# A change to a kernel

A Trainium2 kernel in raw Bass. Each change is traced through the code before it is run; then its result is given, and at the end why.

## The inputs

From the reference program:

~~~python
kernel_name = 'mk_macaron_d1_jaxref_r4_378d84'
~~~

The reference program's inputs, by name, type and shape:

~~~text
L0_attn_x: float32 [4, 1024, 256]
L0_attn_log_dt: float32 [256]
L0_attn_log_A_real: float32 [256, 32]
L0_attn_A_imag: float32 [256, 32]
L0_attn_C_real: float32 [256, 32]
L0_attn_C_imag: float32 [256, 32]
L0_attn_W: float32 [256, 256]
L0_attn_b: float32 [256]
L0_ffn_w1_w: float32 [1024, 256]
L0_ffn_w1_s: float32 [1024]
L0_ffn_w2_w: float32 [1024, 256]
L0_ffn_w2_s: float32 [1024]
L0_ffn_h1_w: float32 [1024, 1024]
L0_ffn_h1_s: float32 [1024]
L0_ffn_h2_w: float32 [1024, 1024]
L0_ffn_h2_s: float32 [1024]
L0_ffn_w3_w: float32 [256, 1024]
L0_ffn_w3_s: float32 [256]
~~~

## The kernel

This version passes the check below. Parts that the changes do not touch are left out, as marked.

~~~python
from contextlib import ExitStack
import concourse.bass as bass
import numpy as np
from concourse import mybir
ALU = mybir.AluOpType
ACT = mybir.ActivationFunctionType
F32 = mybir.dt.float32
F32R = mybir.dt.float32r
I32 = mybir.dt.int32
AX_X = mybir.AxisListType.X
P = 128
B, L, D, N2, HID = 4, 1024, 256, 32, 1024
TOK = L // 2
TILES = 2 * B
ALL = 2 * TILES
J = TOK // P
KD = D // P
KH = HID // P
# ... lines 19 to 34 stand in the diff
AHEAD = 4
PER_U = 3 * KH
ACT_SLOTS = 3
# ... lines 38 to 47 stand in the diff
def shape_constants():
    i = np.arange(P)
    two = np.pi * np.outer(2 * i + 1, i) / 256
# ... lines 51 to 53 left out
    tables = np.stack([c2, s2, c2.T, s2.T, np.cos(four), np.sin(four)], 1)
# ... lines 55 to 57 left out
    ci = c.copy()
    ci[0, 0] = 0.0
    cd, sd = c[:, 0].copy(), s[:, 0].copy()
    cd[0], sd[0] = 0.0, 0.5 / L
    s = s * np.array([-1.0 if b in NEG else 1.0 for b in FREQ])
    is_re = ((i % 64) < 32).astype(float)
# ... lines 64 to 78 stand in the diff
    return T * KH + m + 1
# ... lines 80 to 84 left out
    return (T - 4) // 2 if T in (6, 8, 10, 12) else None
# ... lines 86 to 95 stand in the diff
        return 11, 12
    if second_of(T):
# ... lines 98 to 115 stand in the diff
        for k in range(PER_U):
            if k == norm2_at(T)[0]:
                calls.append(("second", T - 1))
# ... lines 119 to 122 left out
def build(nc, a, out):
    ctx = ExitStack()
    with ctx:
        def sem(name):
            return ctx.enter_context(nc.semaphore(name))
        def scratch(name, shape):
            return nc.dram_tensor(name, shape, F32, kind="Internal").ap()
        x1_d, x2_d = scratch("x1_d", (TILES * TOK, D)), scratch("x2_d", (TILES * TOK, D))
# ... lines 131 to 136 stand in the diff
        size = lambda shape: 4 * int(np.prod(shape[1:]))
        def zone(start, *tensors):
            made = []
            for name, shape, *dt in tensors:
                made.append(nc.alloc_sbuf_tensor_at(name, shape, dt[0] if dt else F32, offset=base + start))
                start += (size(shape) + 31) // 32 * 32
            assert start <= arena_bytes - 32, (start, arena_bytes)
            return (*made, start)
# ... lines 145 to 147 left out
        raws, _ = zone(0, ("raws", [P, WEIGHTS]))
        assert _ == W0
        scales, s3, ident, flip, small, single, flag, expo, stats, mv, vare, rstd, X0 = zone(
# ... lines 151 to 155 left out
        hid_a_hi, hid_a_lo, hid_b_hi, hid_b_lo, xin, act_o, gz, Z0 = zone(
# ... lines 157 to 159 left out
        HB = X0 + 2 * 4 * KH * TOK
        zf, low, _ = zone(HB, ("zf", [P, KD, TOK]), ("low", [P, CHUNK], I32))
# ... lines 162 to 164 left out
        zb, wb, fb, tt, ks, tables, _ = zone(
            Z0, ("zb", [P, 8, D]), ("wb", [P, 8, D]), ("fb", [P, 8, D]), ("tt", [P, 4, D]),
            ("ks", [P, 2, 4, D]), ("tables", [P, 6, P]))
        TAB0 = Z0 + 4 * D * (8 + 8 + 8 + 4 + 8)
# ... lines 169 to 184 stand in the diff
        s_placed, s_raw_d, s_raw, s_scales, s_ahead = (sem(n) for n in (
# ... lines 186 to 195 stand in the diff
            "s_zt", "s_zhi", "s_zlo", "s_u", "s_act", "s_gate", "s_ghi", "s_glo", "s_hi", "s_split", "s_o", "s_upd",
            "s_x"))
        s_zb, s_dv, s_r4, s_rb, s_ef, s_cpe, s_xe, s_ei, s_sce, s_uvp = (sem(n) for n in (
            "s_zb", "s_dv", "s_r4", "s_rb", "s_ef", "s_cpe", "s_xe", "s_ei", "s_sce", "s_uvp"))
        s_of, s_cpo, s_ab, s_oi, s_sco, s_inv, s_yt, s_tr, s_g, s_pj, s_x2, s_x2st = (sem(n) for n in (
            "s_of", "s_cpo", "s_ab", "s_oi", "s_sco", "s_inv", "s_yt", "s_tr", "s_g", "s_pj", "s_x2", "s_x2st"))
        s_prod, s_pre, s_preo, s_wt, s_xc, s_bias = (sem(n) for n in (
            "s_prod", "s_pre", "s_preo", "s_wt", "s_xc", "s_bias"))
        s_mir, s_l1k, s_turn, s_kfin = (sem(n) for n in ("s_mir", "s_l1k", "s_turn", "s_kfin"))
# ... lines 205 to 207 left out
        def bank(i, n=1):
            return ps[:, i:i + n, :].rearrange("p a b -> p (a b)")
# ... lines 210 to 215 left out
        def place(c):
            at = c * CHUNK
            for t in (w1, w2, h1, h2, w3):
                flat = t[:, :, :].rearrange("p k n -> p (k n)")
                n = flat.shape[1]
# ... lines 221 to 228 stand in the diff
                for c in range(first, last):
                    sp.dma_start(raws[:, chunk(c)], a["weights"][:, chunk(c)]).then_inc(s_w[c], 16)
            sp.dma_start(gz[:, :, :], rows(a["x"], 0)).then_inc(s_xg, 16)
            sp.dma_start(ident[:, :], a["ident"]).then_inc(s_ident, 16)
            sp.dma_start(scales[:, :, :], a["scales"]).then_inc(s_scales, 16)
            load_weights(0, 2)
            sp.dma_start(s3[:, :], a["w3_s"]).then_inc(s_const, 16)
# ... lines 236 to 244 stand in the diff
                sp.dma_start(w_d, a["weights"]).then_inc(s_raw_d, 16)
# ... lines 246 to 248 left out
                at = 0
                for t in (w1, w2, h1, h2, w3):
                    flat = t[:, :, :].rearrange("p k n -> p (k n)")
                    sp.dma_start(flat.bitcast(F32), w_d[:, at:at + flat.shape[1]]).then_inc(s_raw, 16)
# ... lines 253 to 285 left out
            def load_batch(c):
# ... lines 287 to 291 left out
                for g in range(2):
                    sp.dma_start(zb[:, g * J:(g + 1) * J], rows(z2_d, 2 * (c - 1) + g)).then_inc(s_zb, 16)
            def store_batch(c):
# ... lines 295 to 300 stand in the diff
                    store_batch(second_of(T - 1))
                if T:
                    store_x(T - 1)
                if T == 5:
# ... lines 305 to 312 stand in the diff
                    load_residual(T)
# ... lines 314 to 319 left out
                elif second:
# ... lines 321 to 324 left out
                    sp.wait_ge(s_inv, second)
                    sp.dma_start(wt, a["proj"]).then_inc(s_wt, 16)
                    sp.dma_start(bias, a["bias"]).then_inc(s_wt, 16)
                    sp.wait_ge(s_yt, second)
                    for g in range(2):
                        sp.dma_start(wb[:, g * J:(g + 1) * J], rows(x1_d, 2 * (second - 1) + g)).then_inc(s_xc, 16)
                    if T <= TILES:
                        load_residual(T)
                    if second < B:
# ... lines 334 to 339 stand in the diff
        def _(pool):
            G = nc.gpsimd
            G.memset(ones[:, :], 1.0)
            G.memset(expo[:, :], -0.5).then_inc(s_one, 1)
            pool.wait_ge(s_one, 1)
            def inverse_root(which, tile):
                n = NORMS[which, tile]
                pool.wait_ge(s_stat, n + 1)
                G.tensor_tensor(rstd[:, :], vare[:, :], expo[:, :], ALU.pow).then_inc(s_rstd, 1)
            def norms(T):
                if norm2_at(T)[0] >= 0:
# ... lines 351 to 433 stand in the diff
                    inverse_root("first", T + 1)
                    pool.wait_ge(s_xc, 32 * second)
                    pool.wait_ge(s_wt, 32 * second)
                    for g in range(2):
                        half = wb[:, g * J:(g + 1) * J]
# ... lines 439 to 449 left out
        def _(act):
            A = nc.scalar.activation
            def hidden(T, k, func, scale):
# ... lines 453 to 461 left out
                A(act_o[:, k % ACT_SLOTS], bank(source), func, scale=scale).then_inc(s_act, 1)
            def load_table(func):
                A(warm[:, :], scales[:, 0, 0:1], func)
            def gated_high(T, m):
                act.wait_ge(s_gate, at_gate(T, m))
                A(hid_a_hi[:, m], gated[:, m % 2], ACT.Copy).then_inc(s_ghi, 1)
            def z_high(T):
# ... lines 469 to 501 stand in the diff
            def copy_odd(c):
                act.wait_ge(s_of, c + 1)
                A(tt[:, 0:2], units(5), ACT.Copy)
                A(tt[:, 2:4], units(6), ACT.Copy).then_inc(s_cpo, 1)
# ... lines 506 to 523 left out
            def finish_taps(i):
                act.wait_ge(s_turn, i + 1)
                if i:
                    A(ks[:, i % 2, 0], ks[:, i % 2, 3], ACT.Copy)
# ... lines 528 to 538 stand in the diff
                    if k == 19:
                        copy_odd(0)
                    for i, after in enumerate((16, 16, 18, 19, 23, 23)):
# ... lines 542 to 558 left out
            for T in range(ALL):
# ... lines 560 to 567 left out
# ... lines 568 to 578 stand in the diff
# ... lines 579 to 585 left out
        def _(dve):
            V = nc.vector
            steps = [0]
            def step(ins):
                ins.then_inc(s_step, 1)
                steps[0] += 1
                dve.wait_ge(s_step, steps[0])
            dv = [0]
            def mark(ins):
                ins.then_inc(s_dv, 1)
                dv[0] += 1
            def marked():
# ... lines 598 to 696 stand in the diff
# ... lines 697 to 710 left out
            def norms(T, k):
                if k == norm2_at(T)[0]:
                    norm_begin(xin, "second", T - 1)
                if k == norm2_at(T)[1]:
                    dve.wait_ge(s_xst, 16 * T)
                    norm_end(xin, "second", T - 1, s_z2)
                if k == norm1_at(T)[0] and T + 1 < ALL:
                    dve.wait_ge(s_xg, 16 * (T + 2))
# ... lines 719 to 753 stand in the diff
# ... lines 754 to 763 left out
            def fold_again():
                marked()
                pairs = wb[:, :, :].rearrange("p (t h j) d -> p t h (j d)", t=2, h=2)
                half = lambda i: zb[:, 4 * i:4 * i + 4].rearrange("p (t j) d -> p t (j d)", t=2)
# ... lines 768 to 1026 left out
            for T in range(ALL):
# ... lines 1028 to 1038 left out
                if T == 0:
# ... lines 1040 to 1043 left out
                    V.tensor_copy(flag[0:1, :], ps[0:1, 4, 0:1]).then_inc(s_flag, 1)
# ... lines 1045 to 1051 stand in the diff
                    z_low(T + 1)
# ... lines 1053 to 1069 left out
        def _(pe):
# ... lines 1071 to 1078 left out
            def product(o, weight, cols, act_, n, dt, after=None):
                for k in range(n):
                    if after:
                        after(k)
                    for i, part in enumerate(act_):
                        last = MM(o, weight[:, k, cols].bitcast(dt), part[:, k].bitcast(dt),
                                  start=(k == 0 and i == 0), stop=(k == n - 1 and i == len(act_) - 1))
                return last
# ... lines 1087 to 1127 left out
            def hidden_end(k, done):
                weight, cols, (hi, lo) = of_hidden(k)
                MM(bank(k % 4), weight[:, KH - 1, cols], lo[:, KH - 1], start=False, stop=True).then_inc(done, 1)
            def layer_three(T, dt):
                pe.wait_ge(s_act, at_u(T, PER_U - 1))
                for j in range(J):
                    o = ps[:, 2 + j // 2, (j % 2) * D:(j % 2 + 1) * D]
                    for k in range(KH):
                        if j == 0:
                            pe.wait_ge(s_split, at_split(T, 2 * KH + k))
                        for i, part in enumerate((hid_a_hi, hid_a_lo)):
# ... lines 1139 to 1161 stand in the diff
            def quarters(o, sine, cosine, x, done):
                MM(ps[:, o, 0:D], tables[:, sine], x[0], start=True, stop=True)
# ... lines 1164 to 1232 left out
            def feed_forward(dt, made):
                for T in range(ALL):
# ... lines 1235 to 1237 left out
                            layer_one(T, m, dt)
# ... lines 1239 to 1245 stand in the diff
                        pe.wait_ge(s_act, at_u(T, PER_U - 3))
# ... lines 1247 to 1275 left out
def spectrum_at(i):
# ... lines 1277 to 1283 stand in the diff
    import concourse.bacc as _bacc
# ... lines 1285 to 1312 left out
~~~

## The check

Each version is built for the chip and then run in the instruction-level simulator with its race detector on. The run must end, and the outputs must be finite and agree with the reference within bounds. A version can fail by a data race, a semaphore race, a deadlock, NaN or inf, wrong values, a read of memory that it has not written, or a refusal by the build. The simulator fills memory that was never written with NaN and refuses most reads of bytes that still belong to an earlier tile.

## Change 1, to the kernel above

~~~diff
--- before.py
+++ after.py
@@ -19,16 +19,16 @@
 EPS = 1e-5
 MAGIC = 1.5 * 2.0 ** 23
 TWO_PI_DOWN = float(np.nextafter(np.float32(2 * np.pi), np.float32(0)))
+PI_DOWN = TWO_PI_DOWN / 2
 INV_TWO_PI = float(1 / (2 * np.pi))
 LOG2E, LN2_HI, LN2_LO = 1.4426950408889634, 0.693359375, -2.12194440e-4
 A8 = L // P
-CH = 8
-SUBS = P // CH
-HALFP = P // 2
-DBL = 7
-SEEDS = DBL + 3
+SEEDS = 10
 EXPS = SEEDS // 2
-KPAR = 2 * A8 + 1 + DBL
+NV, NU = 8, 4
+PIECE = 16
+PIECES = P // PIECE
+SPAN = NU * NV
 CHUNK = 2048
 WEIGHTS = (2 * KD + 2 * KH) * HID + KH * D
 N_CHUNKS = WEIGHTS // CHUNK
@@ -38,10 +38,9 @@
 FREQ = (0, 4, 2, 6, 1, 5, 3, 7)
 NEG = (3, 6, 7)
 C_C, C_S, C_NCI, C_CD, C_SD = 0, 8, 16, 24, 25
-C_PH = 26
-C_MRE, C_MIM = 27, 29
-C_C4, C_S4, C_CA, C_SA = 31, 32, 33, 35
-N_SMALL = 37
+C_M, C_N, C_H, C_RE, C_IM, C_NRE = 26, 27, 28, 30, 31, 32
+C_C4, C_S4, C_CA, C_SA = 33, 34, 35, 37
+N_SMALL = 39
 def groups():
     i = np.arange(P)
     return [i, 255 - i, 511 - i, 256 + i, 1023 - i, 768 + i, 512 + i, 767 - i]
@@ -64,15 +63,11 @@
     half = i // 64
     quarter = np.pi * (2 * i + 1) / 1024
     eighth = [np.pi * (2 * n + 1) / 2048 for n in (i, 255 - i)]
-    cols = [c, s, -ci, cd[:, None], sd[:, None], 0.25 * is_re[:, None],
-            np.stack([2.0 * is_re * (half == h) for h in (0, 1)], 1),
-            np.stack([-2.0 * (1 - is_re) * (half == h) for h in (0, 1)], 1),
+    cols = [c, s, -ci, cd[:, None], sd[:, None],
+            np.stack([2.0 * is_re, -2.0 * (1 - is_re), half == 0, half == 1, is_re, 1 - is_re, -is_re], 1),
             np.cos(quarter)[:, None], np.sin(quarter)[:, None],
             np.stack([np.cos(e) for e in eighth], 1), np.stack([np.sin(e) for e in eighth], 1)]
-    return {"tables": tables, "small": np.concatenate(cols, 1), "taps": np.broadcast_to(np.arange(P), (P, P)),
-            "taps8": np.broadcast_to(P * np.arange(A8), (P, A8)), "ident": np.eye(P), "flip": np.eye(P)[::-1]}
-def seed_at(k):
-    return k // 2 + EXPS * (k % 2)
+    return {"tables": tables, "small": np.concatenate(cols, 1), "ident": np.eye(P), "flip": np.eye(P)[::-1]}
 def at_u(T, k):
     return T * PER_U + k + 1
 def at_gate(T, m):
@@ -86,10 +81,10 @@
 def norm1_at(T):
     if T == 0:
         return 13, 14
-    if T == 1:
-        return 13, 15
-    if T in (2, 3):
-        return 15, 17
+    if T in (1, 2):
+        return 13, 14
+    if T == 3:
+        return 17, 18
     if T == 4:
         return 19, 20
     if first_of(T):
@@ -98,18 +93,18 @@
         return 13, 14
     return 12, 13
 def norm2_at(T):
-    if T == 1:
+    if T in (1, 2):
         return 11, 12
-    if T in (2, 3):
-        return 11, 13
+    if T == 3:
+        return 12, 13
     if T == 4:
         return 18, 19
     if first_of(T):
         return (19, 20) if T <= TILES else (-1, -1)
     return (20, 21) if 4 < T <= TILES else (-1, -1)
-def turned_at(T):
-    return {1: {20: 0, 22: 1}, 2: {8 + 2 * i: 2 + i for i in range(8)},
-            3: {8 + 2 * i: 10 + i for i in range(6)}}.get(T, {})
+MADE = {(2, 17): 0, (2, 19): 1, (2, 21): 2, (3, 8): 3, (3, 9): 4, (3, 10): 5, (3, 11): 6, (3, 14): 7}
+MASKED = {(2, 18): 0, (2, 20): 1, (2, 22): 2, (3, 9): 3, (3, 10): 4, (3, 11): 5, (3, 12): 6, (3, 15): 7}
+MULTIPLIED = {(2, 20): 0, (2, 22): 1, (3, 8): 2, (3, 11): 3, (3, 12): 4, (3, 13): 5, (3, 14): 6, (3, 17): 7}
 def norm_calls():
     calls = [("first", 0)]
     for T in range(ALL):
@@ -131,6 +126,7 @@
         z2_d = scratch("z2_d", (TILES * TOK, D))
         w_d = scratch("w_d", (P, WEIGHTS))
         k_d = scratch("k_d", (P, 8, 4, D))
+        t_d = scratch("t_d", (P, 8 * D))
         arena_bytes = (nc.sbuf_usable_end - nc.sbuf_base - 64) // 32 * 32
         arena = ctx.enter_context(nc.sbuf_tensor("arena", [P, arena_bytes // 4], F32))
         base = (nc.sbuf_base - arena_bytes + 31) // 32 * 32
@@ -169,16 +165,21 @@
         C2F, S2F, C2T, S2T, C4, S4 = range(6)
         ga = fb[:, :, :].rearrange("p u d -> p (u d)").rearrange("p (k t) -> p k t", k=KD)
         wt, bias = tt[:, 0:KD], tt[:, KD]
-        par, taps, _ = zone(TAB0, ("par", [P, 5, P]), ("taps", [P, P]))
-        kp, K1 = zone(Z0, ("kp", [P, P, KPAR]))
+        par, _ = zone(TAB0, ("par", [P, 5, P]))
         tmp, ea, ek, er, et, _ = zone(
-            K1, ("tmp", [P, 21, P]), ("ea", [P, SEEDS, P]), ("ek", [P, EXPS, P]), ("er", [P, EXPS, P]),
+            Z0, ("tmp", [P, 21, P]), ("ea", [P, SEEDS, P]), ("ek", [P, EXPS, P]), ("er", [P, EXPS, P]),
             ("et", [P, EXPS, P]))
-        tap8, taps8, _ = zone(K1 + 4 * P * (21 + SEEDS), ("tap8", [P, 4, HALFP, A8]), ("taps8", [P, A8]))
+        vre, vim, ure, uim, ZS = zone(
+            Z0, ("vre", [P, 2, P, NV]), ("vim", [P, 2, P, NV]), ("ure", [P, 2, P, NU]), ("uim", [P, 2, P, NU]))
+        assert _ <= ZS
+        sn, cs, x12, _ = zone(ZS, ("sn", [P, SEEDS, P]), ("cs", [P, SEEDS, P]), ("x12", [P, 2, P]))
         assert _ <= TAB0
-        ph, dec, table, _ = zone(K1, ("ph", [P, 2, CH, P]), ("dec", [P, CH, P]), ("table", [P, 2, CH, P]))
-        assert _ <= TAB0 - 4 * D * 4
-        kt = zb[:, :, :].rearrange("p u d -> p (u d)").rearrange("p (i j a) -> p i j a", j=2, a=A8)
+        xt, et1, et2, _ = zone(ZS, ("xt", [P, 2, P, NU]), ("et1", [P, P, NU]), ("et2", [P, P, NU]))
+        gm, tab, gr, pt, _ = zone(ZS, ("gm", [P, PIECE, 2, SPAN]), ("tab", [P, 2, PIECE, SPAN]),
+                                  ("gr", [P, PIECE, SPAN]), ("pt", [P, PIECE, SPAN]))
+        assert _ <= TAB0
+        ct, _ = zone(TAB0, ("ct", [P, 2, P, 3]))
+        kt = zb[:, :, :].rearrange("p u d -> p (u d)").rearrange("p (g r j a) -> p g r j a", g=4, j=2, a=A8)
         ps = ctx.enter_context(nc.psum_tensor("ps", [P, 8, 512], F32))
         s_w = [sem(f"s_w{c}") for c in range(N_CHUNKS)]
         s_ident, s_const, s_par, s_taps, s_tab = (sem(n) for n in ("s_ident", "s_const", "s_par", "s_taps", "s_tab"))
@@ -186,10 +187,9 @@
             "s_placed", "s_raw_d", "s_raw", "s_scales", "s_ahead"))
         s_one, s_low, s_wmax, s_wsum, s_flag, s_s3 = (sem(n) for n in (
             "s_one", "s_low", "s_wmax", "s_wsum", "s_flag", "s_s3"))
-        s_step, s_arg, s_fun, s_seeds, s_pstep, s_arg8, s_sin8, s_coef, s_kp, s_prep = (sem(n) for n in (
-            "s_step", "s_arg", "s_fun", "s_seeds", "s_pstep", "s_arg8", "s_sin8", "s_coef", "s_kp", "s_prep"))
-        s_phase, s_dbl, s_rnd, s_red, s_sin, s_table, s_tap, s_kt = (sem(n) for n in (
-            "s_phase", "s_dbl", "s_rnd", "s_red", "s_sin", "s_table", "s_tap", "s_kt"))
+        s_step, s_arg, s_fun, s_seed, s_copied, s_units, s_tabled, s_turned, s_factor, s_masked = (sem(n) for n in (
+            "s_step", "s_arg", "s_fun", "s_seed", "s_copied", "s_units", "s_tabled", "s_turned", "s_factor", "s_masked"))
+        s_tap, s_kev, s_kd, s_kt = (sem(n) for n in ("s_tap", "s_kev", "s_kd", "s_kt"))
         s_xg, s_xr, s_xst, s_z2st = (sem(n) for n in ("s_xg", "s_xr", "s_xst", "s_z2st"))
         s_bn, s_mv, s_stat, s_rstd, s_z, s_z2 = (sem(n) for n in ("s_bn", "s_mv", "s_stat", "s_rstd", "s_z", "s_z2"))
         s_zt, s_zhi, s_zlo, s_u, s_act, s_gate, s_ghi, s_glo, s_hi, s_split, s_o, s_upd, s_x = (sem(n) for n in (
@@ -221,8 +221,6 @@
                 if at < n:
                     return flat[:, at:at + CHUNK]
                 at -= n
-        turns = kp[:, :, 2 * A8]
-        coefficients = ((tmp[:, 19], tmp[:, 20]), (tmp[:, 2], tmp[:, 3]))
         @block.sync
         def _(sp):
             def load_weights(first, last):
@@ -236,9 +234,7 @@
             sp.dma_start(small[:, :], a["small"]).then_inc(s_const, 16)
             load_weights(2, N_CHUNKS)
             sp.dma_start(par[:, :, :], a["s4d"]).then_inc(s_par, 16)
-            sp.dma_start(taps8[:, :], a["taps8"]).then_inc(s_par, 16)
             sp.dma_start(xin[:, :, :], rows(a["x"], 0)).then_inc(s_xr, 16)
-            sp.dma_start(taps[:, :], a["taps"]).then_inc(s_taps, 16)
             sp.dma_start(flip[:, :], a["flip"]).then_inc(s_taps, 16)
             sp.wait_ge(s_flag, 1)
             with sp.If(sp.value_load(flag[0:1, 0:1], min_val=0, max_val=0xFFF * P) != 0):
@@ -295,6 +291,14 @@
                 sp.wait_ge(s_x2, c)
                 for g in range(2):
                     sp.dma_start(rows(x2_d, 2 * (c - 1) + g), wb[:, g * J:(g + 1) * J]).then_inc(s_x2st, 16)
+            def turn_taps():
+                sp.wait_ge(s_kev, 1)
+                sp.dma_start(t_d, wb[:, :, :].rearrange("p u d -> p (u d)")).then_inc(s_kd, 16)
+                sp.wait_ge(s_kd, 16)
+                by_block = t_d.rearrange("(g t) (b f) -> b t g f", g=4, b=4)
+                for b in range(4):
+                    home = zb[32 * b:32 * b + 32].rearrange("t u d -> t (u d)").rearrange("t (g f) -> t g f", g=4)
+                    sp.dma_start(home, by_block[b]).then_inc(s_kt, 16)
             for T in range(ALL):
                 first, second = first_of(T), second_of(T)
                 if second_of(T - 1):
@@ -305,8 +309,7 @@
                     load_batch(1)
                 load_next(T)
                 if T == 4:
-                    sp.wait_ge(s_phase, SUBS)
-                    sp.wait_ge(s_prep, 1)
+                    sp.wait_ge(s_tabled, 1)
                     sp.dma_start(tables[:, :, :], a["tables"]).then_inc(s_tab, 16)
                     for i in range(4):
                         store_taps(i)
@@ -334,6 +337,8 @@
                         load_batch(second + 1)
                 else:
                     load_residual(T)
+                if T == 3:
+                    turn_taps()
             store_x(ALL - 1)
             sp.wait_ge(s_xst, 16 * ALL)
         @block.gpsimd
@@ -351,83 +356,15 @@
                     inverse_root("second", T - 1)
                 if T + 1 < ALL:
                     inverse_root("first", T + 1)
-            steps = [0]
-            def step(ins):
-                ins.then_inc(s_pstep, 1)
-                steps[0] += 1
-                pool.wait_ge(s_pstep, steps[0])
-            def lift8(x, h):
-                return x[:, h * HALFP:(h + 1) * HALFP].unsqueeze(2).to_broadcast([P, HALFP, A8])
-            def angles8(h):
-                pool.wait_ge(s_seeds, 1)
-                pool.wait_ge(s_par, 32)
-                step(G.tensor_tensor(tap8[:, 3], lift8(turns, h),
-                                     taps8[:, :].unsqueeze(1).to_broadcast([P, HALFP, A8]), ALU.mult))
-                for i, quarter_ in enumerate((0.25, 0.0)):
-                    step(G.tensor_scalar(tap8[:, 2], tap8[:, 3], quarter_, MAGIC, ALU.add, ALU.add))
-                    step(G.tensor_scalar(tap8[:, 2], tap8[:, 2], MAGIC, quarter_, ALU.subtract, ALU.subtract))
-                    step(G.tensor_tensor(tap8[:, i], tap8[:, 3], tap8[:, 2], ALU.subtract))
-                pool.sem_inc(s_arg8, 1)
-            def powers8(h):
-                growth = tap8[:, 2]
-                step(G.memset(growth[:, :, 0:1], 1.0))
-                for k in range(3):
-                    n = 1 << k
-                    seed = ea[:, seed_at(DBL + k), h * HALFP:(h + 1) * HALFP]
-                    step(G.tensor_tensor(growth[:, :, n:2 * n], growth[:, :, 0:n],
-                                         seed.unsqueeze(2).to_broadcast([P, HALFP, n]), ALU.mult))
-                pool.wait_ge(s_sin8, 2 * h + 2)
-                lre, lim = tap8[:, 3], tap8[:, 0]
-                step(G.tensor_tensor(lre, tap8[:, 0], growth, ALU.mult))
-                step(G.tensor_tensor(lim, tap8[:, 1], growth, ALU.mult))
-                pool.wait_ge(s_coef, 1)
-                for i, (x1_, x2_) in enumerate(coefficients):
-                    step(G.tensor_tensor(tap8[:, 1], lift8(x1_, h), lre, ALU.mult))
-                    step(G.tensor_tensor(tap8[:, 2], lift8(x2_, h), lim, ALU.mult))
-                    step(G.tensor_tensor(kp[:, h * HALFP:(h + 1) * HALFP, i * A8:(i + 1) * A8], tap8[:, 1], tap8[:, 2],
-                                         ALU.add))
-                pool.sem_inc(s_kp, 1)
-            def phase(c):
-                if c >= 2:
-                    pool.wait_ge(s_table, c - 1)
-                G.tensor_tensor(ph[:, c % 2], kp[:, c * CH:(c + 1) * CH, 2 * A8:2 * A8 + 1].to_broadcast([P, CH, P]),
-                                taps[:, :].unsqueeze(1).to_broadcast([P, CH, P]), ALU.mult).then_inc(s_phase, 1)
-            def doubles(c):
-                if c:
-                    pool.wait_ge(s_table, c)
-                for k in range(DBL):
-                    n = 1 << k
-                    seed = kp[:, c * CH:(c + 1) * CH, 2 * A8 + 1 + k:2 * A8 + 2 + k].to_broadcast([P, CH, n])
-                    G.tensor_tensor(dec[:, :, n:2 * n], dec[:, :, 0:n], seed, ALU.mult).then_inc(s_dbl, 1)
-                    pool.wait_ge(s_dbl, c * DBL + k + 1)
             inverse_root("first", 0)
-            inverse_root("first", 1)
-            angles8(0)
-            powers8(0)
-            inverse_root("second", 0)
-            inverse_root("first", 2)
-            angles8(1)
-            powers8(1)
-            pool.wait_ge(s_prep, 1)
-            pool.wait_ge(s_taps, 32)
-            step(G.memset(dec[:, :, 0:1], 1.0))
-            phase(0)
-            phase(1)
-            doubles(0)
-            phase(2)
-            for T in (2, 3):
-                mine = turned_at(T)
-                for k in range(KH, PER_U):
-                    if k in mine:
-                        doubles(mine[k] - 1)
-                        if mine[k] + 1 < SUBS:
-                            phase(mine[k] + 1)
-                    if k == norm2_at(T)[1]:
-                        inverse_root("second", T - 1)
-                    if k == norm1_at(T)[1]:
-                        inverse_root("first", T + 1)
-            doubles(SUBS - 1)
-            norms(4)
+            norms(0)
+            norms(1)
+            pool.wait_ge(s_seed, 1)
+            for powers, value in ((vre, 1.0), (vim, 0.0), (ure, 1.0), (uim, 0.0)):
+                last = G.memset(powers[:, :, :, 0:1], value)
+            last.then_inc(s_units, 1)
+            for T in (2, 3, 4):
+                norms(T)
             for T in range(5, ALL):
                 first, second = first_of(T), second_of(T)
                 if second:
@@ -469,33 +406,49 @@
                 act.wait_ge(s_zt, T + 1)
                 target = zhi if T else zf[:, :, :]
                 A(target.rearrange("p k n -> p (k n)"), bank(0, 2), ACT.Copy).then_inc(s_zhi, 1)
-            def sines8(h):
-                act.wait_ge(s_arg8, h + 1)
-                for i in (0, 1):
-                    A(tap8[:, i], tap8[:, i], ACT.Sin, scale=TWO_PI_DOWN).then_inc(s_sin8, 1)
+            def sines():
+                act.wait_ge(s_arg, 3)
+                A(sn[:, :], cs[:, :], ACT.Sin, scale=TWO_PI_DOWN).then_inc(s_fun, 1)
+                act.wait_ge(s_fun, 4)
+                A(cs[:, :], cs[:, :], ACT.Sin, scale=PI_DOWN).then_inc(s_fun, 1)
+            def copy_seeds(homes, v, k):
+                for home, seeds in zip(homes, (cs, sn)):
+                    A(home[:, :, :, v], seeds[:, k:k + EXPS + 1:EXPS], ACT.Copy).then_inc(s_copied, 1)
             def prepare(T, k):
-                if T == 0 and k == 11:
+                if T == 0 and k == 10:
                     act.wait_ge(s_arg, 1)
                     A(et[:, 0:2], er[:, 0:2], ACT.Tanh, scale=0.5).then_inc(s_fun, 1)
-                if T == 0 and k == 16:
+                if T == 0 and k == 13:
                     act.wait_ge(s_arg, 2)
-                    A(et[:, 0:EXPS], er[:, 0:EXPS], ACT.Tanh, scale=0.5).then_inc(s_fun, 1)
+                    for i in range(EXPS):
+                        last = A(ea[:, i], tmp[:, 9], ACT.Copy, scale=float(4 ** i))
+                    last.then_inc(s_fun, 1)
                 if T == 0 and k == 19:
-                    act.wait_ge(s_arg, 3)
+                    act.wait_ge(s_arg, 4)
+                    A(et[:, :], er[:, :], ACT.Tanh, scale=0.5)
                     A(tmp[:, 5], tmp[:, 9], ACT.Tanh, scale=0.5).then_inc(s_fun, 1)
-                    for i in (2, 3, 4):
-                        A(tmp[:, 4 + i], tmp[:, i], ACT.Sin, scale=TWO_PI_DOWN).then_inc(s_fun, 1)
-                if T == 1 and k == 2:
-                    sines8(0)
-                if T == 1 and k == 15:
-                    sines8(1)
-            def sines(T, k):
-                c = turned_at(T).get(k - 2)
-                if c is None and k == KH and T > 1:
-                    c = turned_at(T - 1).get(PER_U - 2)
-                if c is not None:
-                    act.wait_ge(s_red, c + 1)
-                    A(ph[:, c % 2], ph[:, c % 2], ACT.Sin, scale=TWO_PI_DOWN).then_inc(s_sin, 1)
+                if T == 1 and k == 19:
+                    act.wait_ge(s_seed, 1)
+                    copy_seeds((vre, vim), 1, 0)
+                    copy_seeds((vre, vim), 2, 1)
+                if T == 1 and k == 20:
+                    copy_seeds((vre, vim), 4, 2)
+                    copy_seeds((ure, uim), 1, 3)
+                    copy_seeds((ure, uim), 2, 4)
+                if T == 2 and k == 10:
+                    act.wait_ge(s_tabled, 1)
+                    act.wait_ge(s_units, 1)
+                    act.wait_ge(s_copied, 10)
+                    A(xt[:, 0], uim[:, 0], ACT.Copy, scale=small[:, C_NRE:C_NRE + 1])
+                    A(xt[:, 1], ure[:, 0], ACT.Copy, scale=small[:, C_RE:C_RE + 1]).then_inc(s_turned, 1)
+                if (T, k) in MASKED:
+                    n = MASKED[T, k]
+                    act.wait_ge(s_factor, n + 1)
+                    if n:
+                        act.wait_ge(s_tap, n)
+                    for j in range(2):
+                        last = A(gm[:, :, j], gr[:, :, :], ACT.Copy, scale=small[:, C_H + j:C_H + j + 1])
+                    last.then_inc(s_masked, 1)
             def copy_even(c):
                 act.wait_ge(s_ef, c + 1)
                 A(fb[:, 4:6], units(7), ACT.Copy).then_inc(s_cpe, 1)
@@ -528,11 +481,13 @@
                 A(ks[:, i % 2, 1], ks[:, i % 2, 2], ACT.Copy, scale=-1.0).then_inc(s_kfin, 1)
             def spectral(T, k):
                 first, second = first_of(T), second_of(T)
-                if T == 3 and k == PER_U - 2:
-                    act.wait_ge(s_tap, SUBS)
-                    for i in (0, 2):
-                        last = A(zb[:, 2 * i:2 * i + 4].rearrange("p u d -> p (u d)"), bank(4 + i, 2), ACT.Copy)
-                    last.then_inc(s_kt, 1)
+                if T == 3 and k == 17:
+                    act.wait_ge(s_tap, PIECES)
+                    sums = ps[:, 4:8, :].rearrange("p n c -> p (n c)").rearrange("p (f a b) -> p b f a", a=A8, b=4)
+                    homes = wb[:, :, :].rearrange("p u d -> p (u d)").rearrange("p (b f a) -> p b f a", b=4, a=A8)
+                    for b in range(4):
+                        last = A(homes[:, b], sums[:, b], ACT.Copy)
+                    last.then_inc(s_kev, 1)
                 if T == 4:
                     if k == 15:
                         copy_even(0)
@@ -568,11 +523,12 @@
                 if T == 0:
                     for c in (0, 1, 8, 9, 10):
                         round_weights(c)
+                if T == 1:
+                    sines()
                 load_table(ACT.Gelu)
                 for k in range(KH, PER_U):
                     hidden(T, k, ACT.Gelu, scales[:, k // KH + 1, k % KH:k % KH + 1])
                     prepare(T, k)
-                    sines(T, k)
                     spectral(T, k)
                 load_table(ACT.Silu)
                 if T + 1 < ALL:
@@ -598,99 +554,171 @@
                 dve.wait_ge(s_dv, dv[0])
             def col(i):
                 return small[:, i:i + 1]
-            def reduce_turns(out_, x, r, quarter_):
-                step(V.tensor_scalar(r, x, quarter_, MAGIC, ALU.add, ALU.add))
-                step(V.tensor_scalar(r, r, MAGIC, quarter_, ALU.subtract, ALU.subtract))
-                return V.tensor_tensor(out_, x, r, ALU.subtract)
-            def exp_reduce(x, n):
-                k_, r_ = ek[:, 0:n], er[:, 0:n]
-                step(V.tensor_scalar(k_, x, LOG2E, 127.0, ALU.mult, ALU.add))
-                step(V.tensor_scalar(k_, k_, 254.0, 0.0, ALU.min, ALU.max))
-                step(V.tensor_scalar(k_, k_, MAGIC, -MAGIC - 127.0, ALU.add, ALU.add))
-                step(V.scalar_tensor_tensor(et[:, 0:n], k_, -LN2_HI, x, ALU.mult, ALU.add))
-                step(V.scalar_tensor_tensor(r_, k_, -LN2_LO, et[:, 0:n], ALU.mult, ALU.add))
-                step(V.tensor_scalar(k_, k_, MAGIC + 127.0, None, ALU.add))
-                return V.tensor_scalar(k_.bitcast(I32), k_.bitcast(I32), 23, None, ALU.logical_shift_left)
+            def exp_reduce(x, n, part):
+                k_, r_, h = ek[:, 0:n], er[:, 0:n], et[:, 0:n]
+                if part == 0:
+                    step(V.tensor_scalar(k_, x, LOG2E, 127.0, ALU.mult, ALU.add))
+                    step(V.tensor_scalar(k_, k_, 254.0, 0.0, ALU.min, ALU.max))
+                if part == 1:
+                    step(V.tensor_scalar(k_, k_, MAGIC, -MAGIC - 127.0, ALU.add, ALU.add))
+                    step(V.scalar_tensor_tensor(h, k_, -LN2_HI, x, ALU.mult, ALU.add))
+                    step(V.scalar_tensor_tensor(r_, k_, -LN2_LO, h, ALU.mult, ALU.add))
+                if part == 2:
+                    step(V.tensor_scalar(k_, k_, MAGIC + 127.0, None, ALU.add))
+                    return V.tensor_scalar(k_.bitcast(I32), k_.bitcast(I32), 23, None, ALU.logical_shift_left)
             def exp_finish(out_, n):
                 h, r_ = et[:, 0:n], er[:, 0:n]
-                step(V.tensor_scalar(r_, h, -1.0, 1.0, ALU.mult, ALU.add))
-                step(V.reciprocal(r_, r_))
                 step(V.scalar_tensor_tensor(r_, h, 1.0, r_, ALU.add, ALU.mult))
                 return V.tensor_tensor(out_, r_, ek[:, 0:n], ALU.mult)
             ldt, lar, ai, cr, ci = (par[:, i] for i in range(5))
             dt_, ar, decay = tmp[:, 0], tmp[:, 1], tmp[:, 9]
-            th, cosw, sinw, sinh = tmp[:, 5], tmp[:, 6], tmp[:, 7], tmp[:, 8]
+            th, versed = tmp[:, 5], tmp[:, 6]
             em1, nre, nim, q1, q2, qre, qim = (tmp[:, i] for i in (11, 12, 13, 14, 15, 16, 17))
             a2, mre, mim, mix = tmp[:, 18], tmp[:, 4], tmp[:, 10], tmp[:, 9]
             def cross(out_, x0, y0, x1, y1, op):
                 V.tensor_tensor(q1, x0, y0, ALU.mult)
                 step(V.tensor_tensor(q2, x1, y1, ALU.mult))
                 step(V.tensor_tensor(out_, q1, q2, op))
+            def power(k):
+                return cs[:, k:k + EXPS + 1:EXPS], sn[:, k:k + EXPS + 1:EXPS]
+            def product(out_, x, y, temp, part):
+                (x0, x1), (y0, y1) = x, (y if part == 0 else y[::-1])
+                V.tensor_tensor(out_[part], x0, y0, ALU.mult)
+                step(V.tensor_tensor(temp, x1, y1, ALU.mult))
+                return V.tensor_tensor(out_[part], out_[part], temp, ALU.add if part else ALU.subtract)
+            def third_power(re, im):
+                return re[:, :, :, 3], im[:, :, :, 3]
             def prepare(T, k):
                 if T == 0 and k == 9:
-                    dve.wait_ge(s_par, 32)
-                    exp_reduce(par[:, 0:2], 2).then_inc(s_arg, 1)
+                    dve.wait_ge(s_par, 16)
+                    for part in range(3):
+                        last = exp_reduce(par[:, 0:2], 2, part)
+                    last.then_inc(s_arg, 1)
                 if T == 0 and k == 11:
                     dve.wait_ge(s_fun, 1)
+                    step(V.tensor_scalar(er[:, 0:2], et[:, 0:2], -1.0, 1.0, ALU.mult, ALU.add))
+                    step(V.reciprocal(er[:, 0:2], er[:, 0:2]))
+                if T == 0 and k == 12:
                     step(exp_finish(tmp[:, 0:2], 2))
-                    step(V.scalar_tensor_tensor(decay, ar, -1.0, dt_, ALU.mult, ALU.mult))
+                    V.scalar_tensor_tensor(decay, ar, -1.0, dt_, ALU.mult, ALU.mult).then_inc(s_arg, 1)
                     step(V.tensor_tensor(tmp[:, 10], ai, dt_, ALU.mult))
-                    V.tensor_scalar(turns, tmp[:, 10], INV_TWO_PI, None, ALU.mult)
-                    for i in range(EXPS):
-                        last = V.tensor_scalar(ea[:, i], decay, float(4 ** i), None, ALU.mult)
+                    step(V.tensor_scalar(cs[:, 0], tmp[:, 10], INV_TWO_PI, None, ALU.mult))
+                if T == 0 and k == 15:
+                    for first, n in ((1, 1), (2, 2), (4, 1), (5, 5)):
+                        step(V.tensor_scalar(cs[:, first:first + n], cs[:, 0:n], float(2 ** first), None, ALU.mult))
+                    step(V.tensor_scalar(sn[:, :], cs[:, :], MAGIC, -MAGIC, ALU.add, ALU.add))
+                if T == 0 and k == 16:
+                    V.tensor_tensor(cs[:, :], cs[:, :], sn[:, :], ALU.subtract).then_inc(s_arg, 1)
+                    dve.wait_ge(s_fun, 2)
+                    exp_reduce(ea[:, 0:EXPS], EXPS, 0)
+                if T == 0 and k == 17:
+                    exp_reduce(ea[:, 0:EXPS], EXPS, 1)
+                if T == 0 and k == 18:
+                    exp_reduce(ea[:, 0:EXPS], EXPS, 2).then_inc(s_arg, 1)
+                if T == 0 and k == 19:
+                    V.tensor_tensor(a2, ar, ar, ALU.mult)
+                    step(V.tensor_tensor(q1, ai, ai, ALU.mult))
+                    step(V.tensor_tensor(q2, a2, q1, ALU.add))
+                    step(V.reciprocal(a2, q2))
+                if T == 0 and k == 20:
+                    dve.wait_ge(s_fun, 3)
+                    step(V.tensor_scalar(er[:, :], et[:, :], -1.0, 1.0, ALU.mult, ALU.add))
+                if T == 0 and k in (20, 21):
+                    for i in range(EXPS)[0 if k == 20 else 2:2 if k == 20 else EXPS]:
+                        last = V.reciprocal(er[:, i], er[:, i])
                     step(last)
-                if T == 0 and k == 12:
-                    exp_reduce(ea[:, 0:EXPS], EXPS).then_inc(s_arg, 1)
-                if T == 0 and k == 15:
-                    step(reduce_turns(tmp[:, 2], turns, tmp[:, 11], 0.25))
-                    step(reduce_turns(tmp[:, 3], turns, tmp[:, 11], 0.0))
-                if T == 0 and k == 16:
-                    step(V.tensor_scalar(tmp[:, 10], turns, 0.5, None, ALU.mult))
-                    reduce_turns(tmp[:, 4], tmp[:, 10], tmp[:, 11], 0.0).then_inc(s_arg, 1)
-                if T == 0 and k == 17:
-                    dve.wait_ge(s_fun, 2)
+                if T == 1 and k == 8:
                     step(exp_finish(ea[:, 0:EXPS], EXPS))
                     step(V.tensor_tensor(ea[:, EXPS:], ea[:, 0:EXPS], ea[:, 0:EXPS], ALU.mult))
-                if T == 0 and k == 18:
-                    for i in range(DBL):
-                        last = V.tensor_copy(kp[:, :, 2 * A8 + 1 + i], ea[:, seed_at(i)])
-                    last.then_inc(s_seeds, 1)
-                if T == 0 and k == 20:
-                    dve.wait_ge(s_fun, 6)
+                if T == 1 and k == 9:
+                    dve.wait_ge(s_fun, 5)
+                    step(V.scalar_tensor_tensor(cs[:, :], cs[:, :], -2.0, cs[:, :], ALU.mult, ALU.mult))
+                    step(V.tensor_copy(versed, cs[:, 0]))
+                    step(V.tensor_scalar(cs[:, :], cs[:, :], 1.0, None, ALU.add))
+                if T == 1 and k == 10:
                     step(V.tensor_scalar(q1, th, -1.0, 1.0, ALU.mult, ALU.add))
                     step(V.reciprocal(q2, q1))
                     step(V.scalar_tensor_tensor(em1, th, 2.0, q2, ALU.mult, ALU.mult))
-                    step(V.tensor_tensor(q1, sinh, sinh, ALU.mult))
-                    step(V.tensor_tensor(q2, em1, cosw, ALU.mult))
-                    V.scalar_tensor_tensor(nre, q1, -2.0, q2, ALU.mult, ALU.add)
-                    step(V.scalar_tensor_tensor(nim, em1, 1.0, sinw, ALU.add, ALU.mult))
-                if T == 0 and k == 21:
-                    step(V.tensor_tensor(a2, ar, ar, ALU.mult))
-                    step(V.tensor_tensor(q1, ai, ai, ALU.mult))
-                    step(V.tensor_tensor(q2, a2, q1, ALU.add))
-                    step(V.reciprocal(a2, q2))
-                if T == 0 and k == 22:
+                    step(V.tensor_tensor(q2, em1, cs[:, 0], ALU.mult))
+                    V.tensor_tensor(nre, q2, versed, ALU.add)
+                    step(V.scalar_tensor_tensor(nim, em1, 1.0, sn[:, 0], ALU.add, ALU.mult))
+                if T == 1 and k == 15:
                     cross(mre, cr, nre, ci, nim, ALU.subtract)
                     cross(mim, cr, nim, ci, nre, ALU.add)
-                if T == 0 and k == 23:
+                if T == 1 and k == 16:
                     cross(mix, mim, ai, mre, ar, ALU.subtract)
                     step(V.tensor_tensor(qre, mix, a2, ALU.mult))
                     cross(mix, mim, ar, mre, ai, ALU.add)
                     step(V.scalar_tensor_tensor(qim, mix, -1.0, a2, ALU.mult, ALU.mult))
-                if T == 1 and k in (4, 5):
-                    i = k - 4
-                    x1_, x2_ = coefficients[i]
-                    V.tensor_scalar(q1, qim, col(C_MIM + i), None, ALU.mult)
-                    step(V.tensor_scalar(q2, qim, col(C_MRE + i), None, ALU.mult))
-                    V.scalar_tensor_tensor(x1_, qre, col(C_MRE + i), q1, ALU.mult, ALU.add)
-                    last = V.scalar_tensor_tensor(x2_, qre, col(C_MIM + i), q2, ALU.mult, ALU.subtract)
-                    if i:
-                        last.then_inc(s_coef, 1)
+                if T == 1 and k == 17:
+                    V.tensor_scalar(q1, qim, col(C_N), None, ALU.mult)
+                    step(V.tensor_scalar(q2, qim, col(C_M), None, ALU.mult))
+                    V.scalar_tensor_tensor(x12[:, 0], qre, col(C_M), q1, ALU.mult, ALU.add)
+                    step(V.scalar_tensor_tensor(x12[:, 1], qre, col(C_N), q2, ALU.mult, ALU.subtract))
+                if T == 1 and k in (17, 18):
+                    seeds = (sn, cs)[k - 17][:, :].rearrange("p (i h) q -> p i h q", h=2)
+                    sizes = ea[:, :].rearrange("p (h i) q -> p i h q", h=2)
+                    last = V.tensor_tensor(seeds, seeds, sizes, ALU.mult)
+                    if k == 17:
+                        step(last)
+                    else:
+                        last.then_inc(s_seed, 1)
+                if T == 1 and k == 19:
+                    dve.wait_ge(s_seed, 1)
+                    for part in range(2):
+                        step(product(third_power(vre, vim), power(0), power(1), ct[:, :, :, 0], part))
+                if T == 1 and k == 20:
+                    for part in range(2):
+                        step(product(third_power(ure, uim), power(3), power(4), ct[:, :, :, 0], part))
+                if (T, k) in ((1, 21), (2, 8)):
+                    part = 2 - T
+                    if T == 1:
+                        dve.wait_ge(s_copied, 4)
+                    x = vre[:, :, :, 1:4], vim[:, :, :, 1:4]
+                    y = [h.unsqueeze(3).to_broadcast([P, 2, P, 3]) for h in power(2)]
+                    last = product((vre[:, :, :, 5:8], vim[:, :, :, 5:8]), x, y, ct[:, :, :, :], T - 1)
+                    if T == 1:
+                        step(last)
+                    else:
+                        last.then_inc(s_tabled, 1)
+                if T == 2 and k == 10:
+                    dve.wait_ge(s_tabled, 1)
+                    dve.wait_ge(s_copied, 10)
+                    dve.wait_ge(s_units, 1)
+                    V.tensor_tensor(et1[:, :, :], lift(1), uim[:, 1], ALU.mult)
+                    step(V.tensor_tensor(et2[:, :, :], lift(0), uim[:, 1], ALU.mult))
+                    step(V.tensor_tensor(uim[:, 1], lift(1), ure[:, 1], ALU.mult))
+                if T == 2 and k == 15:
+                    step(V.tensor_tensor(uim[:, 1], uim[:, 1], et2[:, :, :], ALU.subtract))
+                    step(V.tensor_tensor(ure[:, 1], lift(0), ure[:, 1], ALU.mult))
+                    step(V.tensor_tensor(ure[:, 1], ure[:, 1], et1[:, :, :], ALU.add))
+                if T == 2 and k == 16:
+                    dve.wait_ge(s_turned, 1)
+                    V.scalar_tensor_tensor(ure[:, 0], ure[:, 0], col(C_IM), xt[:, 0], ALU.mult, ALU.add)
+                    step(V.scalar_tensor_tensor(uim[:, 0], uim[:, 0], col(C_IM), xt[:, 1], ALU.mult, ALU.add))
+                if (T, k) in MADE:
+                    make_factors(MADE[T, k])
+            def lift(i):
+                return x12[:, i].unsqueeze(2).to_broadcast([P, P, NU])
+            def make_factors(n):
+                q = slice(n * PIECE, (n + 1) * PIECE)
+                wide = [P, PIECE, NU, NV]
+                for s_, out_ in ((0, tab[:, n % 2]), (1, gr[:, :, :])):
+                    if s_ == 0 and n >= 2:
+                        dve.wait_ge(s_tap, n - 1)
+                    if s_ == 1 and n:
+                        dve.wait_ge(s_masked, n)
+                    out_ = out_.rearrange("p q (u v) -> p q u v", v=NV)
+                    extra = pt[:, :, :].rearrange("p q (u v) -> p q u v", v=NV)
+                    for to, u, v in ((out_, (uim, ure)[s_], vre), (extra, (ure, uim)[s_], vim)):
+                        last = V.tensor_tensor(to, u[:, s_, q].unsqueeze(3).to_broadcast(wide),
+                                                v[:, s_, q].unsqueeze(2).to_broadcast(wide), ALU.mult)
+                    step(last)
+                    last = V.tensor_tensor(out_, out_, extra, ALU.add)
+                    if s_:
+                        last.then_inc(s_factor, 1)
                     else:
                         step(last)
-                if T == 1 and k == 19:
-                    dve.wait_ge(s_kp, 2)
-                    dve.sem_inc(s_prep, 1)
             def norm_begin(x, which, tile):
                 n = NORMS[which, tile]
                 for j in range(J):
@@ -719,35 +747,14 @@
                     norm_begin(gz, "first", T + 1)
                 if k == norm1_at(T)[1] and T + 1 < ALL:
                     norm_end(gz, "first", T + 1, s_z)
-            def turn_steps(c):
-                p_, r_ = ph[:, c % 2], table[:, c % 2]
-                dve.wait_ge(s_phase, c + 1)
-                if c >= 2:
-                    dve.wait_ge(s_tap, c - 1)
-                V.tensor_scalar(r_, p_, col(C_PH), MAGIC, ALU.add, ALU.add).then_inc(s_rnd, 1)
-                dve.wait_ge(s_rnd, 2 * c + 1)
-                V.tensor_scalar(r_, r_, MAGIC, col(C_PH), ALU.subtract, ALU.subtract).then_inc(s_rnd, 1)
-                dve.wait_ge(s_rnd, 2 * c + 2)
-                V.tensor_tensor(p_, p_, r_, ALU.subtract).then_inc(s_red, 1)
-            def table_step(c):
-                dve.wait_ge(s_sin, c + 1)
-                dve.wait_ge(s_dbl, (c + 1) * DBL)
-                V.tensor_tensor(table[:, c % 2], ph[:, c % 2], dec[:, :, :], ALU.mult).then_inc(s_table, 1)
-            def tap_tables(T, k):
-                c = turned_at(T).get(k)
-                if c is not None:
-                    if c:
-                        table_step(c - 1)
-                    turn_steps(c)
-                if T == 3 and k == 20:
-                    table_step(SUBS - 1)
             def fold_taps(m):
-                plain = lambda i: kt[:, :, :, i].rearrange("p i j -> p j i")
-                mirror = lambda n: ps[:, 4 + n // 2, (n % 2) * D:(n % 2 + 1) * D].rearrange("p (j i) -> p j i", j=2)
+                plain = lambda i: kt[:, :, :, :, i].rearrange("p g r j -> p j r g")
+                channels = lambda x: x.rearrange("p (j r g) -> p j r g", j=2, g=4)
+                mirror = lambda n: channels(ps[:, 4 + n // 2, (n % 2) * D:(n % 2 + 1) * D])
                 j = m // 2
                 near, far = ((plain(0), mirror(3)), (mirror(0), plain(6)), (mirror(1), plain(4)),
                              (plain(2), mirror(2)))[j]
-                target = wb[:, 4 * (m % 2) + j].rearrange("p (j i) -> p j i", j=2)
+                target = channels(wb[:, 4 * (m % 2) + j])
                 if m == 0:
                     dve.wait_ge(s_mir, 1)
                 last = V.tensor_tensor(target, near, far, ALU.subtract if m % 2 else ALU.add)
@@ -1045,7 +1052,6 @@
                 for k in range(KH, PER_U):
                     split(T, k)
                     prepare(T, k)
-                    tap_tables(T, k)
                     spectral(T, k)
                     norms(T, k)
                 if T + 1 < ALL:
@@ -1139,23 +1145,21 @@
                             last = MM(o, part[:, k, j * P:(j + 1) * P].bitcast(dt), w3[:, k].bitcast(dt),
                                       start=(k == 0 and i == 0), stop=(k == KH - 1 and i == 1))
                 last.then_inc(s_o, 1)
-            def tap_step(c):
-                pe.wait_ge(s_table, c + 1)
-                for i in range(c * CH, (c + 1) * CH):
-                    last = MM(ps[:, 4 + i // 32, (i % 32) * 2 * A8:(i % 32 + 1) * 2 * A8], table[:, c % 2, i % CH, :],
-                              kp[:, i, 0:2 * A8], start=True, stop=True)
+            def multiply_taps(n):
+                pe.wait_ge(s_masked, n + 1)
+                for i in range(PIECE):
+                    r, g = divmod(n * PIECE + i, 4)
+                    width = 2 * SPAN
+                    at = r % 8 * width
+                    last = MM(ps[SPAN * g:SPAN * (g + 1), 4 + r // 8, at:at + width], tab[:, n % 2, i],
+                              gm[:, i].rearrange("p j a -> p (j a)"), start=True, stop=True)
                 last.then_inc(s_tap, 1)
-            def tap_steps(T, k):
-                c = turned_at(T).get(k - 2) if k > KH else turned_at(T - 1).get(PER_U - 2)
-                if c:
-                    tap_step(c - 1)
-                if T == 3 and k == 22:
-                    tap_step(SUBS - 1)
             def mirror_taps():
-                pe.wait_ge(s_kt, 1)
+                pe.wait_ge(s_kt, 16 * 4)
+                pe.wait_ge(s_taps, 16)
                 for n, i in enumerate((1, 3, 5, 7)):
                     last = MM(ps[:, 4 + n // 2, (n % 2) * D:(n % 2 + 1) * D], flip[:, :],
-                              kt[:, :, :, i].rearrange("p i j -> p j i"), start=True, stop=True)
+                              kt[:, :, :, :, i].rearrange("p g r j -> p j r g"), start=True, stop=True)
                 last.then_inc(s_mir, 1)
             def flat(x):
                 return x.rearrange("p u d -> p (u d)")
@@ -1239,7 +1243,8 @@
                     for k in range(KH if T else KH + made, PER_U):
                         if T == 0 and k == 2 * KH:
                             pe.wait_ge(s_placed, N_CHUNKS)
-                        tap_steps(T, k)
+                        if (T, k) in MULTIPLIED:
+                            multiply_taps(MULTIPLIED[T, k])
                         spectral(T, k)
                         hidden(T, k, dt)
                     if T + 1 < ALL:
@@ -1277,7 +1282,7 @@
     return slice(2 * i, 2 * i + 2) if i < 4 else slice(2 * (i - 4), 2 * (i - 4) + 2)
 NAMES = {"x": (TILES * TOK, D), "weights": (P, WEIGHTS), "scales": (P, 4, KH), "w3_s": (P, D),
          "s4d": (P, 5, P), "proj": (P, KD, D), "bias": (P, D), "tables": (P, 6, P),
-         "small": (P, N_SMALL), "taps": (P, P), "taps8": (P, A8), "ident": (P, P), "flip": (P, P)}
+         "small": (P, N_SMALL), "ident": (P, P), "flip": (P, P)}
 def blocks(m):
     return m.reshape(-1, P, m.shape[-1]).transpose(1, 0, 2)
 def kernel(**inputs):
~~~

### Trace

1. Hunks in order.
- Constants: `SEEDS`, `NV, NU = 8, 4`, `PIECE`, `SPAN`; `small` grows to 39 columns; `taps` and `taps8` are dropped.
- Norm positions and the `MADE`, `MASKED`, `MULTIPLIED` tables.
- DRAM `t_d`; SBUF overlays `vre`, `vim`, `ure`, `uim`, `sn`, `cs`, `x12`, `xt`, `et1`, `et2`, `gm`, `tab`, `gr`, `pt`, `ct`; a new `kt` view.
- Semaphores: `s_seed`, `s_copied`, `s_units`, `s_tabled`, `s_turned`, `s_factor`, `s_masked`, `s_kev`, `s_kd`.
- Sync: `turn_taps`. Pool: memsets replace the doublings.
- Scalar: `sines`, seed copies, masks, evacuation. Vector: `prepare`, `make_factors`, `fold_taps`. PE: `multiply_taps` into banks 4 to 7, `mirror_taps`.

2. Space, relative to Z0. tmp 10752 + ea 5120 + three of 2560 = 23552. The four power tables take 8192 + 8192 + 4096 + 4096 = 24576 = ZS, so `assert _ <= ZS` holds. sn, cs and x12 end at 24576 + 11264 = 35840. gm 4096, tab 4096, gr 2048, pt 2048 end at exactly 36864 = TAB0 (4·256·36). `ct` is 2·128·3·4 = 3072 bytes, the size of `tables`. All asserts hold.

3. Small columns: 8+8+8+1+1 = 26, then seven (26..32), C4 33, S4 34, CA 35..36, SA 37..38, total 39. H0 is 28, H1 29, RE 30, IM 31, NRE 32, as stacked.

4. `s_arg` and `s_fun`. Vector raises `s_arg` at T0 k=9, 12, 16, 18. Scalar waits for 1 at k=10, 2 at 13, 4 at 19, and 3 in `sines`. `s_fun` rises to 1 (k=10), 2 (k=13), 3 (k=19), then 4 and 5 in `sines`. Vector waits for 1 at k=11, 2 at 16, 3 at 20, 5 at T1 k=9. Each producer sits earlier in k than its consumer, and each semaphore has one incrementing engine. `s_par` has one DMA left and the wait is 16; `flip` alone raises `s_taps` to 16, which `mirror_taps` awaits.

5. Seeds. `((1,1),(2,2),(4,1),(5,5))` fills cs[k] = 2^k·turns for k=0..9. Reduction to the nearest integer leaves at most half a turn; sin(2πx) goes to sn, sin(πx) to cs, and -2s²+1 is the cosine. `versed` keeps cos-1, so nre = em1·cos + (cos-1). ea[i] is exp(4^i·decay), ea[5+i] its square; `(i h)` index 2i+h meets `(h i)` index 5h+i, which is exponent 2^(2i+h). The magnitudes match.

6. Can a seed copy overwrite live tmp? Copies into vre and vim (bytes 0 to 16384) hit tmp and ea. Scalar waits `s_seed` 1, raised at T1 k=18 after the last read of ea. x12 was stepped at k=17, so tmp is dead. Pool memsets wait on the same value. Closed by `last.then_inc(s_seed, 1)`.

7. Power tables. The slice k:k+6:5 selects k and k+5. Seeds 0,1,2 give v=1,2,4; seeds 3,4 give u=1,2, meaning 8 and 16; set 1 is those times 32. Vector forms power 3 from seeds 0·1 and 3·4, then v 5..7 from v 1..3 times seed 2, after `wait_ge(s_copied, 4)`. Copies total 4+6 = 10, matching the later wait. v=0 is not read before `s_units`. ct overlays par, whose last readers are the T1 k=15,16 crosses on the same engine. tables DMA waits `s_tabled`, whose increment is on the last ct read.

8. Overlays at T2 k=10: xt and et1/et2 cover sn and cs. Both engines wait for `s_tabled` 1 and `s_copied` 10, so every seed reader is done. Scalar reads only set 0 while Vector changes set 1. Vector changes set 0 at k=16 after `s_turned` 1. gm covers xt, and is first written after `s_factor` 1, which follows the stepped k=16. tab covers et1/et2 and pt covers x12, last read at k=15. No byte is still live.

9. Algebra. For real rows set 0 becomes (-uim, ure), so tab = uim'·vre + ure'·vim = Re; imaginary rows stay Im. Set 1: ure' = L0·ure + L1·uim, uim' = L1·ure - L0·uim, so gr = L0·Re + L1·Im. Real rows have L0 = 2qre, L1 = -2qim: 2Re(qW). Imaginary rows have L0 = -2qim, L1 = -2qre: -2Im(qW). Their contraction is 2Re(q·w^l·W^h), as wanted.

10. Piece pipeline, possible cycle? n=0: factor at Vector (2,17), mask (2,18), multiply before hidden (2,20). n=1: Vector (2,19) needs masked 1; Scalar (2,20) needs factor 2 and tap 1, available before hidden 20. n=4: Vector (3,9) needs tap 3 from PE (3,8) and masked 4 from Scalar (3,9), which needs factor 4 from Vector (3,8). Scalar (3,10) needs tap 4 from PE (3,11), which needs only masked 4. n=5: Vector (3,10) needs tap 4 and masked 5; PE reaches k=11 without a printed need for Vector's later work. n=7: Vector (3,14) needs tap 6 at PE (3,13) and masked 7 at Scalar (3,12); Scalar (3,15) needs tap 7 at PE (3,14); PE (3,17) needs masked 8. No printed cycle; the body of `hidden` is left out.

11. Reuse. tab slot n%2 is rewritten after tap n-1, which covers piece n-2. gm is rewritten after tap n, gr after masked n. pt is overwritten by the next piece after an unstepped final add. Is this a race? It is a write after a read on Vector. The Trainium skill's Vector page says the queue is strict FIFO and measures stale data for read-after-write; for this direction it only describes the pipe emptying before the next op. Intervening splits lie between the pieces, and no new read depends on an unwaited write. Small risk remains.

12. Matmuls. lhsT is tab[:, n%2, i], [128,32]; rhs is 64 columns; output is partitions 32g..32g+31, bank 4+r//8, columns 64·(r%8). Last: i=127 gives r=31, g=3, bank 7, columns 448..511. In bounds, starting at quadrants. Each is its own start/stop group. The Trainium skill's PSUM page says `first_mm` clears bits and not data, so neighbours in the bank survive. Hidden uses banks 0..3.

13. Evacuation at (3,17) waits tap 8. Column r·64+j·32+h with h=4a+b is regrouped as (b, f=2r+j, a). Writing wb overwrites vim, whose last reader precedes factor 8 and hence tap 8. t_d has rows (g,t), columns (b,f). Home partition 32b+t gets (g,r,j,a), so time is t+32b+128a and channel j·128+4r+g, which `channels` uses. `wait_ge(s_kd, 16)` orders the DRAM write before its reads; four DMAs give `s_kt` 64. Their destination zb overlays vre, dead by then. Fold later writes wb, after `s_kd` through `s_mir`.

14. Operands: make_factors uses [P,16,4,8], three free dims, all SBUF. Pool touches no PSUM. `ACT.Copy` is used with a per-partition scale; the skill's Scalar page allows a pointer scale, so nothing printed refuses it.

15. Norms: T=3 has (12,13) then (17,18), disjoint; T=1 and 2 have (11,12),(13,14). Pool's `norms` order matches. Its `s_seed` wait comes after norms(1), whose final step is at k=14, before k=18. Sync blocks in `turn_taps` only after T=3's printed loads, waiting on Scalar k=17. No cycle shows.

16. The riskiest new access is the evacuation through wb, t_d and zb, closed by `s_tap` PIECES, `s_kd` 16 and `s_kt` 64. Leftover doubts are the unstepped pt reuse and unprinted waits in `hidden`. The forecast is a pass.

Verdict before the run: it passes the check (chance of passing: 77 in 100).

### Result

The version passed the check. It also gave the right result on a Trainium2 chip.

## Why change 1 passed

A near version failed with a data race:

~~~text
RaceCondition: Single-core race (core 0)
READ(uim_91) without proper synchronization with prior op WRITE(uim_91) which is Pool instruction #15, but this READ is only synchronized with Pool instructions through #11.
Prior Instruction I-422 :  PL Memset out=[dt.float32@uim_91_set:[[1024, 128], [4, 256]]] mode=Const constant=0  update:S[s_units]++1
Current Instruction I-776 : ACT Activation wait:S[s_tabled]>=1 out=[dt.float32@xt_95_set:[[1024, 128], [1, 512]]] in=[dt.float32@uim_91_set:[[1024, 128], [1, 512]], 0, dt.float32@small_59_set+32:[[39, 128], [1, 1]], 0] func=ActivationFunctionType.Copy 
  Fi
~~~

From that version to this one:

~~~diff
--- before.py
+++ after.py
@@ -438,4 +438,6 @@
                 if T == 2 and k == 10:
                     act.wait_ge(s_tabled, 1)
+                    act.wait_ge(s_units, 1)
+                    act.wait_ge(s_copied, 10)
                     A(xt[:, 0], uim[:, 0], ACT.Copy, scale=small[:, C_NRE:C_NRE + 1])
                     A(xt[:, 1], ure[:, 0], ACT.Copy, scale=small[:, C_RE:C_RE + 1]).then_inc(s_turned, 1)
~~~

The easiest place to break is the Scalar block at `T == 2 and k == 10`. `A(xt[:, 0], uim[:, 0], ACT.Copy, ...)` reads all four `u` lanes of set 0. Lanes 1 and 2 come from Scalar's `copy_seeds`, lane 3 from Vector's `product`, and lane 0 only from Pool's memset.

`s_tabled` proves nothing about that memset: Vector raises it at (2, 8), and its own first `dve.wait_ge(s_units, 1)` comes later, at (2, 10). The order comes from `act.wait_ge(s_units, 1)`, met by `last.then_inc(s_units, 1)` on the fourth memset, the one of `uim`.

The near version lacked that wait. Its message names the pair: Pool memset I-422 on `uim_91_set`, carrying `S[s_units]++1`, against Activation I-776, which waits only `S[s_tabled]>=1`. The read was ordered through Pool instruction #11, the memset is #15.

The added `act.wait_ge(s_copied, 10)` covers other pairs: `xt` lies over the first 4096 of the 5120 bytes of `sn`, which five of the ten seed copies read, and lanes 1 and 2 of `ure` and `uim`, which this block reads, are written by four of the copies. The message does not name those pairs, and a version lacking only that wait was not run.

The deciding rule, from the code and the message: where no barrier stands between, a reader needs a wait that covers the writes of each other engine that produces the bytes, and one engine's semaphore does not cover another engine's writes unless it was raised after a wait that covers them, on that other or on something that waited for it.

The trace in hindsight. The forecast was right. Steps 6 to 8 decided it through the seed, copy and table waits. No step misreads the printed code, but step 11 misattributes one statement: the Vector page does not say that the queue is strict FIFO. Coverage has a gap, too: step 7 speaks of `s_units` only for v=0, and step 8 credits `s_tabled` and `s_copied`. Neither closes Scalar's read of lane u=0 of `uim` and `ure`, the near version's fault.

Step 10 rested on the left-out body of `hidden`; the run ended, so no deadlock arose there. Step 11's doubt on `pt` did not show as a fault: the simulator, with its race detector on, raised nothing, and the chip run gave the right result. Step 14's per-partition scale on `ACT.Copy` was accepted.

To carry over. When a table's lanes are filled by several engines, list the writer of every lane, the constant lane 0 included, and check that each reading engine itself waits for each writer or on something that waited for it.
